# A change to a kernel

A Trainium2 kernel in Tile for eight cores. Each change is traced through the code before it is run; then its result is given, and at the end why.

## The inputs

From the reference program:

~~~python
kernel_name = 'mk_prb_d2_jaxref_r8_9c1601'
~~~

The reference program's inputs, by name, type and shape, before any split over the cores:

~~~text
L0_attn_hidden_states: bfloat16 [2, 1024, 256]
L0_attn_q_w: bfloat16 [256, 256]
L0_attn_q_b: bfloat16 [256]
L0_attn_k_w: bfloat16 [256, 256]
L0_attn_k_b: bfloat16 [256]
L0_attn_v_w: bfloat16 [256, 256]
L0_attn_v_b: bfloat16 [256]
L0_attn_o_w: bfloat16 [256, 256]
L0_attn_o_b: bfloat16 [256]
L0_ffn_W_up: bfloat16 [1024, 256]
L0_ffn_W_gate: bfloat16 [1024, 256]
L0_ffn_W_down: bfloat16 [256, 1024]
L1_attn_q_w: bfloat16 [256, 256]
L1_attn_k_w: bfloat16 [256, 256]
L1_attn_v_w: bfloat16 [256, 256]
L1_attn_q_b: bfloat16 [256]
L1_attn_k_b: bfloat16 [256]
L1_attn_v_b: bfloat16 [256]
L1_attn_out_w: bfloat16 [256, 256]
L1_attn_out_b: bfloat16 [256]
L1_ffn_SU_ug: bfloat16 [256]
L1_ffn_SU_dp: bfloat16 [1024]
L1_ffn_Wscale_ug: bfloat16 [2048]
L1_ffn_Wscale_dp: bfloat16 [256]
L1_ffn_W_up: bfloat16 [1024, 256]
L1_ffn_W_gate: bfloat16 [1024, 256]
L1_ffn_W_down: bfloat16 [256, 1024]
~~~

## The kernel

This version passes the check below.

~~~python
import ml_dtypes
import numpy as np
from concourse import mybir
import concourse.bass as bass
AF = mybir.ActivationFunctionType
OP = mybir.AluOpType
AX = mybir.AxisListType
BF = mybir.dt.bfloat16
F32 = mybir.dt.float32
ALL = ("core_a", "core_b", "hbm")
GROUPS = [list(range(8))]
def input_shard_spec():
    spec = {"L0_attn_hidden_states": ("core_a", ("core_b", "hbm"), None)}
    for n in ("L0_attn_q_w", "L0_attn_k_w", "L0_attn_v_w", "L0_attn_o_w",
              "L1_attn_q_w", "L1_attn_k_w", "L1_attn_v_w", "L1_attn_out_w",
              "L0_ffn_W_up", "L0_ffn_W_gate",
              "L1_ffn_W_up", "L1_ffn_W_gate", "L1_ffn_W_down"):
        spec[n] = (ALL, None)
    spec["L0_ffn_W_down"] = (None, ALL)
    spec["L1_ffn_Wscale_dp"] = (ALL,)
    return spec
def _hadamard(n):
    h = np.ones((1, 1), np.float32)
    while h.shape[0] < n:
        h = np.block([[h, h], [h, -h]])
    return h.astype(np.float32)
def kernel(tc, ins, outs):
    nc = tc.nc
    V, S, G, PE, SP = nc.vector, nc.scalar, nc.gpsimd, nc.tensor, nc.sync
    out = outs[0]
    of = out[:, :, :].flatten_outer_dims()
    p = np.arange(128)
    h128 = _hadamard(128)
    eye = np.eye(128, dtype=np.float32)
    blk = (p[:, None] // 16 == p[None, :] // 16).astype(np.float32)
    cst_a = nc.inline_tensor(np.concatenate([eye, -eye], 1).astype(ml_dtypes.bfloat16), name="cst_a")
    cst_b = nc.inline_tensor(np.concatenate([blk, h128, -h128], 1).astype(ml_dtypes.bfloat16), name="cst_b")
    inv = 1.0 / 10000.0 ** (np.arange(0, 16, 2, dtype=np.float32) / 16)
    ang = np.arange(1024, dtype=np.float32)[None, :] * inv[p % 8][:, None].astype(np.float32)
    sgn = np.where(p % 16 < 8, -1.0, 1.0)[:, None]
    rope = np.zeros((128, 4, 2, 256), np.float32)
    rope[:, :, 0, :] = np.cos(ang).reshape(128, 4, 256)
    rope[:, :, 1, :] = (np.sin(ang) * sgn).reshape(128, 4, 256)
    rope_d = nc.inline_tensor(rope.transpose(1, 0, 2, 3).copy(), name="rope_tab")
    ET = mybir.EngineType
    with tc.sbuf_pool(name="sb", bufs=1) as sb, \
            tc.manual_schedule(engines={ET.PE, ET.Activation, ET.DVE, ET.Pool, ET.SP}):
        def T(shape, dt, name):
            return sb.tile(shape, dt, name=name)
        def mm(o, l, r, first, last=False):
            PE.matmul(o, lhsT=l, rhs=r, start=first, stop=last, skip_group_check=True)
        def fl(ap):
            return ap.rearrange("p a b -> p (a b)")
        gshape = {"easum": [128, 8, 3], "e0": [128, 8, 8, 32], "e2u": [128, 8, 256], "e2g": [128, 8, 256],
                  "ekv": [128, 8, 34], "e2b": [128, 8, 256], "e1": [128, 12, 8, 32], "e3a": [128, 8, 512], "ek0": [128, 8, 256],
                  "ev": [128, 8, 512], "ek1": [128, 8, 256], "e3b": [128, 8, 256], "fin0": [128, 8, 256],
                  "fin1": [128, 8, 256]}
        gat = {n: T(sh, F32 if n in ("easum", "ekv") else BF, n) for n, sh in gshape.items()}
        cctx = tc.collective(replica_groups=GROUPS, shared_outs=[t[:] for t in gat.values()], sems=len(gat))
        cc = cctx.__enter__()
        gsem = dict(zip(gat, cc.sems))
        def bcast(n, src, pat="R p f -> S p R f"):
            cc.remote_dma_broadcast_einops(gat[n][:], src, remote_sem=gsem[n], repeat=pat)
            cc.wait_inc(gsem[n], 16, acquire=[gat[n][:]])
        u0 = T([128, 3, 256], BF, "u0")
        SP.dma_start(out=u0[:, 0, :], in_=ins["L0_ffn_W_up"][:, :])
        SP.dma_start(out=u0[:, 1, :], in_=ins["L0_ffn_W_gate"][:, :])
        SP.dma_start(out=u0[:, 2, :].rearrange("p (t e) -> p t e", t=2),
                     in_=ins["L0_ffn_W_down"][:, :].rearrange("(t p) e -> p t e", p=128))
        ca = T([128, 256], BF, "ca")
        SP.dma_start(out=ca[:], in_=cst_a[:, :])
        wn0 = T([128, 256], BF, "wn0")
        x = T([128, 2, 256], BF, "x")
        SP.dma_start(out=x[:], in_=ins["L0_attn_hidden_states"][0, :, :].rearrange("(t p) d -> p t d", p=128))
        for i, n in enumerate(("q", "k", "v", "o")):
            (SP, SP, G, G)[i].dma_start(out=wn0[32 * i:32 * i + 32, :], in_=ins[f"L0_attn_{n}_w"][:, :])
        cbm = T([128, 384], BF, "cbm")
        ident, nident = ca[:, 0:128], ca[:, 128:256]
        mask, had, nhad = cbm[:, 0:128], cbm[:, 128:256], cbm[:, 256:384]
        rowb = T([128, 8, 256], BF, "rowb")
        V.memset(rowb[:], 0.0)
        rows = {}
        for i, n in enumerate(("L0_attn_k_b", "L0_attn_v_b", "L0_attn_q_b", "L0_attn_o_b", "L1_attn_k_b",
                               "L1_attn_v_b", "L1_attn_q_b", "L1_attn_out_b")):
            rows[n] = rowb[:, i, :]
        def row_dma(n):
            SP.dma_start(out=rows[n][0:1, :], in_=ins[n][:].unsqueeze(0))
        wn1 = T([128, 256], BF, "wn1")
        for i, n in enumerate(("q", "k", "v", "out")):
            SP.dma_start(out=wn1[32 * i:32 * i + 32, :], in_=ins[f"L1_attn_{n}_w"][:, :])
        for n in ("L0_attn_k_b", "L0_attn_v_b", "L0_attn_q_b"):
            row_dma(n)
        pid_g = G.partition_id()
        brA = T([12, 128], BF, "brA")
        wsc = ins["L1_ffn_Wscale_ug"][:].rearrange("(a r p) -> a r p", a=2, r=8)
        G.dma_start(out=brA[0:2, :].unsqueeze(1), in_=wsc[:, bass.ds(pid_g, 1), :])
        u1 = T([128, 2, 256], BF, "u1")
        SP.dma_start(out=cbm[:], in_=cst_b[:, :])
        SP.dma_start(out=brA[2:4, :], in_=ins["L1_ffn_SU_ug"][:].rearrange("(t p) -> t p", t=2))
        SP.dma_start(out=brA[4:12, :], in_=ins["L1_ffn_SU_dp"][:].rearrange("(t p) -> t p", t=8))
        SP.dma_start(out=u1[:, 0, :], in_=ins["L1_ffn_W_up"][:, :])
        SP.dma_start(out=u1[:, 1, :], in_=ins["L1_ffn_W_gate"][:, :])
        for n in ("L0_attn_o_b", "L1_attn_k_b", "L1_attn_q_b", "L1_attn_v_b"):
            row_dma(n)
        pid_sp = SP.partition_id()
        cs = T([128, 2, 256], F32, "cs")
        pos = SP.snap(pid_sp % 4)
        SP.dma_start(out=cs[:].unsqueeze(0).rearrange("a p b c -> p a b c"),
                     in_=rope_d[bass.ds(pos, 1), :, :, :].rearrange("a p b c -> p a b c"))
        d1 = T([32, 1024], BF, "d1")
        SP.dma_start(out=d1[:], in_=ins["L1_ffn_W_down"][:, :])
        dsc = T([32, 1], BF, "dsc")
        SP.dma_start(out=dsc[:], in_=ins["L1_ffn_Wscale_dp"][:].unsqueeze(1))
        row_dma("L1_attn_out_b")
        wrm = T([128, 512], BF, "wrm")
        V.memset(wrm[:], 0.0)
        ones = T([128, 256], BF, "ones")
        V.memset(ones[:], 0.0)
        V.memset(ones[0:1, :], 1.0)
        rsw = T([128, 2, 256], BF, "rsw")
        V.memset(rsw[:], 0.0)
        onesf = T([128, 128], F32, "onesf")
        V.memset(onesf[:], 1.0)
        pwr = T([128, 2], F32, "pwr")
        V.memset(pwr[:], -0.5)
        epsc = T([128, 1], F32, "epsc")
        V.memset(epsc[:], 1e-6)
        va = T([128, 2, 2, 130], BF, "va")
        V.memset(va[:, :, :, 128:130], 1.0)
        pid_v = V.partition_id()
        b4 = V.snap((pid_v // 4) * 4)
        dum = T([128, 1], F32, "dum")
        S.activation(dum[:], epsc[:], AF.Exp)
        psa = tc.psum_pool(name="psa", bufs=1)
        pa = psa.__enter__()
        nps = [0]
        def PS(bank, shape, dt, name):
            nps[0] += 1
            return pa.tile(shape, dt, name=name, tag=f"p{nps[0]}", bufs=1, offset=2048 * bank)
        def warm(n, cols=512):
            w = PS(7, [128, 512], F32, "w")
            for _ in range(n):
                mm(w[:, 0:cols], wrm[:, 0:128], wrm[:, 0:cols], True, True)
        asum = T([128, 3], F32, "asum")
        ajunk = T([128, 3, 256], BF, "ajunk")
        for i in range(3):
            S.activation(ajunk[:, i, :], u0[:, i, :], AF.Abs, accum_out=asum[:, i:i + 1])
        easum = gat["easum"]
        bcast("easum", asum[:])
        def ln_stats(src, tag):
            mv = T([128, 2, 2], F32, f"mv{tag}")
            ve = T([128, 2], F32, f"ve{tag}")
            rs = T([128, 2], F32, f"rs{tag}")
            for t in range(2):
                st = T([128, 6], F32, f"st{tag}{t}")
                V.bn_stats(out=st[:], in_=src[:, t, :])
                V.bn_aggr(out=mv[:, t, :], in_=st[:])
                V.tensor_scalar(ve[:, t:t + 1], mv[:, t, 1:2], 1e-5, None, OP.add)
                G.tensor_tensor(rs[:, t:t + 1], ve[:, t:t + 1], pwr[:, 0:1], OP.pow)
            return mv, rs
        def ln_apply(src, mv, rs, tag):
            xn = T([128, 2, 256], BF, f"xn{tag}")
            xt = T([128, 2, 256], BF, f"xt{tag}")
            pt = [PS((3, 4)[kt], [128, 2, 128], BF, f"pt{tag}{kt}") for kt in range(2)]
            for t in range(2):
                V.tensor_scalar(xn[:, t, :], src[:, t, :], mv[:, t, 0:1], rs[:, t:t + 1], OP.subtract, OP.mult)
                for kt in range(2):
                    PE.transpose(pt[kt][:, t, :], xn[:, t, 128 * kt:128 * kt + 128], ident)
            S.copy(xt[:, 0, :], fl(pt[0][:]))
            V.tensor_copy(xt[:, 1, :], fl(pt[1][:]))
            return xt
        warm(8)
        pw0 = PS(0, [128, 2, 128], BF, "pw0")
        for kt in range(2):
            PE.transpose(pw0[:, kt, :], wn0[:, 128 * kt:128 * kt + 128], ident)
        wt0 = T([128, 256], BF, "wt0")
        S.copy(wt0[:], fl(pw0[:]))
        e0 = gat["e0"]
        bcast("e0", wt0[:].rearrange("p (a c) -> p a c", c=32), "R p a c -> S p a R c")
        e0v = e0[:].rearrange("p (k m) r c -> p k m (r c)", k=2)
        mv0, rs0 = ln_stats(x, "0")
        pas = PS(1, [128, 24], F32, "pas")
        mm(pas[:], onesf[:], fl(easum[:]), True, True)
        warm(5)
        tsum = T([128, 3], F32, "tsum")
        V.tensor_reduce(tsum[:], pas[:].rearrange("p (r c) -> p c r", c=3), AX.X, OP.add)
        scl = T([128, 3], F32, "scl")
        V.tensor_scalar(scl[:], tsum[:], 1.0 / 262144.0, 1e-8, OP.mult, OP.add)
        thr = T([128, 2, 3], F32, "thr")
        V.tensor_scalar(thr[:, 0, :], scl[:], 0.5, None, OP.mult)
        V.tensor_scalar(thr[:, 1, :], scl[:], -0.5, None, OP.mult)
        hs0 = thr[:, 0, 0:1]
        tq = T([128, 3, 2, 256], BF, "tq")
        wt2 = T([128, 3, 256], BF, "wt2")
        def quant(i, bank):
            V.tensor_scalar(tq[:, i, 0, :], u0[:, i, :], thr[:, 0, i:i + 1], None, OP.is_gt)
            V.tensor_scalar(tq[:, i, 1, :], u0[:, i, :], thr[:, 1, i:i + 1], None, OP.is_lt)
            pw2 = PS(bank, [128, 2, 128], F32, "pw2")
            for h in range(2):
                mm(pw2[:, h, :], tq[:, i, 0, 128 * h:128 * h + 128], ident, h == 0)
                mm(pw2[:, h, :], tq[:, i, 1, 128 * h:128 * h + 128], nident, False, True)
            S.copy(wt2[:, i, :], fl(pw2[:]))
            bcast(("e2u", "e2g", "e2b")[i], wt2[:, i, :])
        quant(0, 2)
        xt0 = ln_apply(x, mv0, rs0, "0")
        quant(1, 5)
        e2 = [gat["e2u"][:].rearrange("p r (k c) -> p r k c", k=2), gat["e2g"][:].rearrange("p r (k c) -> p r k c", k=2)]
        e2b = gat["e2b"]
        vb = T([128, 8, 16, 32], BF, "vb")
        V.memset(vb[:, :, :, 16:32], 0.0)
        V.memset(vb[:, :, :, 16:17], 1.0)
        pw1 = PS(0, [128, 2, 128], BF, "pw1")
        for kt in range(2):
            PE.transpose(pw1[:, kt, :], wn1[:, 128 * kt:128 * kt + 128], ident)
        wt1 = T([128, 2, 192], BF, "wt1")
        S.copy(wt1[:, :, 0:128], pw1[:])
        wsrc = pw1[:, :, 0:64].rearrange("p k (g a d) -> p k g a d", a=2, d=8)
        wsv = wt1[:, :, 128:192].rearrange("p k (g a d) -> p k g a d", a=2, d=8)
        for a in range(2):
            S.copy(wsv[:, :, :, a, :], wsrc[:, :, :, 1 - a, :])
        e1 = gat["e1"]
        e1v = e1[:].rearrange("p (k m) r c -> p k m (r c)", k=2)
        warm(2)
        h0 = T([128, 8, 256], BF, "h0")
        th = T([128, 4, 512], BF, "th")
        ta = T([128, 4, 512], BF, "ta")
        gg = T([128, 4, 512], BF, "gg")
        def ffn0_mm(i, fp, bank):
            pf = PS(bank, [128, 2, 256], F32, "pf")
            for f in range(2):
                for kt in range(2):
                    mm(pf[:, f, :], e2[i][:, 2 * fp + f, kt, :], xt0[:, kt, :], kt == 0 and f == 0, kt == 1)
            return pf
        def ffn0_up(fp, bank):
            pf = ffn0_mm(0, fp, bank)
            S.activation(th[:, fp, :], fl(pf[:]), AF.Tanh, scale=hs0)
            V.scalar_tensor_tensor(ta[:, fp, :], th[:, fp, :], 1.0, fl(pf[:]), OP.add, OP.mult)
        def ffn0_gate(fp, bank, eng):
            pf = ffn0_mm(1, fp, bank)
            S.activation(gg[:, fp, :], fl(pf[:]), AF.Copy, scale=cprod[:])
            eng.tensor_tensor(fl(h0[:, 2 * fp:2 * fp + 2, :]), ta[:, fp, :], gg[:, fp, :], OP.mult)
        pk = [PS((1, 5)[t], [128, 256], F32, f"pk{t}") for t in range(2)]
        pv0 = PS(3, [128, 2, 256], F32, "pv0")
        mk = T([128, 2, 256], F32, "mk")
        kp = T([128, 2, 256], BF, "kp")
        for t in range(2):
            mm(pk[t][:], ones[:, 0:128], rows["L0_attn_k_b"], True)
            for kt in range(2):
                mm(pk[t][:], xt0[:, kt, 128 * t:128 * t + 128], e0v[:, kt, 1, :], False, kt == 1)
            S.activation(mk[:, t, :], pk[t][:], AF.Relu, scale=-1.0)
            S.activation(mk[:, t, :], mk[:, t, :], AF.Exp, scale=-1.0)
            V.scalar_tensor_tensor(kp[:, t, :], pk[t][:], 0.0, mk[:, t, :], OP.max, OP.add)
        for t in range(2):
            mm(pv0[:, t, :], ones[:, 0:128], rows["L0_attn_v_b"], t == 0)
            for kt in range(2):
                mm(pv0[:, t, :], xt0[:, kt, 128 * t:128 * t + 128], e0v[:, kt, 2, :], False, kt == 1)
        S.copy(va[:, :, :, 0:128], pv0[:].rearrange("p t (m c) -> p t m c", m=2))
        ffn0_up(0, 2)
        pc = PS(1, [128, 2, 130], F32, "pc")
        for t in range(2):
            for m in range(2):
                mm(pc[:, m, :], kp[:, t, 128 * m:128 * m + 128], va[:, t, m, :], m == 0 and t == 0, t == 1)
        kvm = T([128, 2, 128], F32, "kvm")
        V.tensor_tensor(kvm[:], pc[:, :, 0:128], mask.unsqueeze(1).to_broadcast([128, 2, 128]), OP.mult)
        kvs = T([128, 2, 17], F32, "kvs")
        V.tensor_copy(kvs[:, :, 16:17], pc[:, :, 128:129])
        V.tensor_reduce(kvs[:, :, 0:16], kvm[:].rearrange("p m (h e) -> p m e h", h=8), AX.X, OP.add)
        ekv = gat["ekv"]
        bcast("ekv", fl(kvs[:]))
        ffn0_up(1, 0)
        cprod = T([128, 1], F32, "cprod")
        V.tensor_scalar(cprod[:], scl[:, 0:1], scl[:, 1:2], scl[:, 2:3], OP.mult, OP.mult)
        V.tensor_scalar(cprod[:], cprod[:], 0.5, None, OP.mult)
        pq = PS(4, [128, 2, 256], F32, "pq")
        for m in range(2):
            mm(pq[:, m, :], rows["L0_attn_q_b"][:, 128 * m:128 * m + 128], ones[:, :], m == 0)
            for kt in range(2):
                mm(pq[:, m, :], e0v[:, kt, 0, 128 * m:128 * m + 128], xt0[:, kt, :], False, kt == 1)
        mq = T([128, 2, 256], F32, "mq")
        qp = T([128, 2, 256], BF, "qp")
        S.activation(mq[:], pq[:], AF.Relu, scale=-1.0)
        S.activation(mq[:], mq[:], AF.Exp, scale=-1.0)
        V.scalar_tensor_tensor(fl(qp[:]), fl(pq[:]), 0.0, fl(mq[:]), OP.max, OP.add)
        ffn0_up(2, 5)
        quant(2, 7)
        bcast("e1", wt1[:].rearrange("p a (m c) -> p (a m) c", c=32), "R p a c -> S p a R c")
        kvt = T([128, 34], F32, "kvt")
        V.tensor_reduce(kvt[:], ekv[:, bass.ds(b4, 4), :].rearrange("p r f -> p f r"), AX.X, OP.add)
        kvtv = kvt[:].rearrange("p (m f) -> p m f", m=2)
        kbd = T([128, 2, 136], BF, "kbd")
        maskv = mask.rearrange("p (h e) -> p h e", h=8)
        for m in range(2):
            V.tensor_scalar(kbd[:, m, 128:136], maskv[:, :, 0], kvtv[:, m, 16:17], None, OP.mult)
            V.tensor_tensor(kbd[:, m, 0:128].rearrange("p (h e) -> p h e", h=8), maskv,
                            kvtv[:, m, 0:16].unsqueeze(1).to_broadcast([128, 8, 16]), OP.mult)
        ffn0_gate(0, 2, G)
        ffn0_up(3, 3)
        an = T([128, 2, 256], BF, "an")
        rz0 = T([128, 2, 2, 8], F32, "rz0")
        pn = []
        for t in range(2):
            pn.append(PS((1, 4)[t], [128, 2, 136], F32, f"pn{t}"))
            for m in range(2):
                mm(pn[t][:, m, :], qp[:, m, 128 * t:128 * t + 128], kbd[:, m, :], m == 0, True)
        ffn0_gate(1, 0, G)
        for t in range(2):
            V.tensor_scalar(rz0[:, t, :, :], pn[t][:, :, 128:136], 1e-6, None, OP.add)
        for t in range(2):
            V.reciprocal(rz0[:, t, :, :], rz0[:, t, :, :])
        for t in range(2):
            for m in range(2):
                V.tensor_tensor(an[:, t, 128 * m:128 * m + 128].rearrange("p (h e) -> p h e", h=8),
                                pn[t][:, m, 0:128].rearrange("p (h e) -> p h e", h=8),
                                rz0[:, t, m, :].unsqueeze(2).to_broadcast([128, 8, 16]), OP.mult)
        ffn0_gate(2, 2, V)
        y0 = PS(6, [128, 2, 256], F32, "y0")
        for t in range(2):
            mm(y0[:, t, :], ones[:, 0:128], rows["L0_attn_o_b"], t == 0)
            mm(y0[:, t, :], ident, x[:, t, :], False)
        pat = PS(1, [128, 2, 256], BF, "pat")
        for t in range(2):
            for m in range(2):
                PE.transpose(pat[:, m, 128 * t:128 * t + 128], an[:, t, 128 * m:128 * m + 128], ident)
        ffn0_gate(3, 5, V)
        at0 = T([128, 2, 256], BF, "at0")
        S.copy(at0[:], pat[:])
        for f in range(4):
            for t in range(2):
                mm(y0[:, t, :], h0[:, f, 128 * t:128 * t + 128], e2b[:, f, :], False)
        for t in range(2):
            for m in range(2):
                mm(y0[:, t, :], at0[:, m, 128 * t:128 * t + 128], e0v[:, m, 3, :], False)
        for f in range(4, 8):
            for t in range(2):
                mm(y0[:, t, :], h0[:, f, 128 * t:128 * t + 128], e2b[:, f, :], False, f == 7)
        pcb = PS(7, [128, 12], BF, "pcb")
        PE.transpose(pcb[:], brA[:], ident[0:12, 0:12])
        cb = T([128, 12], F32, "cb")
        S.copy(cb[:], pcb[:])
        su_ug, su_dp = cb[:, 2:4], cb[:, 4:12]
        du = T([128, 2, 128], BF, "du")
        for i in range(2):
            G.tensor_scalar(du[:, i, :], ident, cb[:, i:i + 1], (1.0 / 32.0, 1.0 / 16.0)[i], OP.mult, OP.mult)
        for i, n in enumerate(("L1_attn_k_b", "L1_attn_q_b")):
            for a in range(2):
                G.tensor_copy(rsw[0:1, i, :].rearrange("p (g a d) -> p g a d", a=2, d=8)[:, :, a, :],
                              rows[n][0:1, :].rearrange("p (g a d) -> p g a d", a=2, d=8)[:, :, 1 - a, :])
        par = T([128, 2], F32, "par")
        pm = mask.rearrange("p (a b) -> p a b", b=32)
        mv1, rs1 = ln_stats(y0, "1")
        for e in range(2):
            V.tensor_reduce(par[:, e:e + 1], pm[:, :, 16 * e:16 * e + 1].rearrange("p a b -> p (a b)"), AX.X, OP.max)
        pu1 = PS(0, [128, 4, 128], F32, "pu1")
        for i in range(2):
            for kt in range(2):
                mm(pu1[:, 2 * i + kt, :], u1[:, i, 128 * kt:128 * kt + 128], du[:, i, :], i == 0 and kt == 0, True)
        ut = T([128, 4, 128], BF, "ut")
        S.copy(ut[:], pu1[:])
        utv = ut[:].rearrange("p (i k) c -> p i k c", i=2)
        ph1 = PS(2, [128, 2, 2, 128], F32, "ph1")
        for k2 in range(2):
            for kt in range(2):
                mm(ph1[:, :, k2, :], nhad if (k2 == 1 and kt == 1) else had, utv[:, :, kt, :], k2 == 0 and kt == 0, kt == 1)
        wt3 = T([128, 2, 2, 128], BF, "wt3")
        for k2 in range(2):
            S.activation(wt3[:, :, k2, :], ph1[:, :, k2, :], AF.Copy, scale=su_ug[:, k2:k2 + 1])
        e3a = gat["e3a"]
        e3av = e3a[:].rearrange("p r (i k c) -> p r i k c", i=2, k=2)
        bcast("e3a", wt3[:].rearrange("p a b c -> p (a b c)"))
        x1 = T([128, 2, 256], F32, "x1")
        warm(4)
        xt1 = ln_apply(y0, mv1, rs1, "1")
        kT = T([128, 2, 256], BF, "kT")
        qT = T([128, 2, 256], BF, "qT")
        ek = [gat["ek0"], gat["ek1"]]
        ev = gat["ev"]
        def proj(pp, mi, n, m):
            bs = (rows[n], rsw[:, 1 - mi, :])
            for j, mm_ in enumerate((mi, mi + 4)):
                mm(pp[:, j, :], bs[j][:, 128 * m:128 * m + 128], ones[:, :], j == 0)
                for kt in range(2):
                    mm(pp[:, j, :], e1v[:, kt, mm_, 128 * m:128 * m + 128], xt1[:, kt, :], False, kt == 1)
        def ropes(dst, pp, m):
            ra = sb.tile([128, 2, 256], F32, name="ra", tag="ra", bufs=2)
            V.tensor_tensor(ra[:], pp[:], cs[:], OP.mult)
            V.tensor_tensor(dst[:, m, :], ra[:, 0, :], ra[:, 1, :], OP.add)
        qm = T([128, 2, 2, 2, 128], BF, "qm")
        def qmask(m):
            for e in range(2):
                V.tensor_scalar(qm[:, m, :, e, :], qT[:, m, :].rearrange("p (t c) -> p t c", t=2), par[:, e:e + 1], None, OP.mult)
        S.copy(x1[:], y0[:])
        pk0 = PS(0, [128, 2, 256], F32, "pk0")
        proj(pk0, 1, "L1_attn_k_b", 0)
        ropes(kT, pk0, 0)
        bcast("ek0", kT[:, 0, :])
        pv = PS(1, [128, 2, 256], F32, "pv")
        for t in range(2):
            mm(pv[:, t, :], ones[:, 0:128], rows["L1_attn_v_b"], t == 0)
            for kt in range(2):
                mm(pv[:, t, :], xt1[:, kt, 128 * t:128 * t + 128], e1v[:, kt, 2, :], False, kt == 1)
        vn = T([128, 2, 256], BF, "vn")
        S.copy(vn[:], pv[:])
        ev = gat["ev"]
        bcast("ev", fl(vn[:]))
        pq0 = PS(2, [128, 2, 256], F32, "pq0")
        proj(pq0, 0, "L1_attn_q_b", 0)
        ropes(qT, pq0, 0)
        qmask(0)
        h1 = T([128, 8, 256], BF, "h1")
        th1 = T([128, 8, 256], BF, "th1")
        gt1 = T([128, 8, 256], BF, "gt1")
        pgs = []
        def ffn1_gate(h, bank):
            pf = PS(bank, [128, 2, 256], F32, "pg")
            for f in range(2):
                for kt in range(2):
                    mm(pf[:, f, :], e3av[:, 2 * h + f, 1, kt, :], xt1[:, kt, :], kt == 0 and f == 0, kt == 1)
            S.activation(fl(th1[:, 2 * h:2 * h + 2, :]), fl(pf[:]), AF.Tanh, scale=0.5)
            pgs.append(pf)
        def ffn1_silu(h):
            V.scalar_tensor_tensor(fl(gt1[:, 2 * h:2 * h + 2, :]), fl(th1[:, 2 * h:2 * h + 2, :]), 1.0, fl(pgs[h][:]), OP.add, OP.mult)
        kb = [T([128, 4, 2, 128], BF, f"kb{m}") for m in range(2)]
        def kcopy(m):
            V.tensor_copy(kb[m][:].rearrange("p r t c -> p r (t c)"), ek[m][:, bass.ds(b4, 4), :])
        def vcopy():
            for t in range(2):
                V.tensor_copy(vb[:].rearrange("p (r t) h c -> p r t h c", t=2)[:, :, t, :, 0:16],
                              ev[:, bass.ds(b4, 4), 256 * t:256 * t + 256].rearrange("p r (h c) -> p r h c", h=16))
        ffn1_gate(0, 3)
        ffn1_gate(1, 6)
        ffn1_silu(0)
        kcopy(0)
        ffn1_silu(1)
        pk1 = PS(4, [128, 2, 256], F32, "pk1")
        proj(pk1, 1, "L1_attn_k_b", 1)
        ffn1_gate(2, 5)
        ffn1_gate(3, 7)
        ropes(kT, pk1, 1)
        bcast("ek1", kT[:, 1, :])
        y1 = None
        pus = [None] * 4
        def ffn1_up(f):
            h = f // 2
            if f % 2 == 0:
                pus[h] = PS(7, [128, 2, 256], F32, "pu")
            for kt in range(2):
                mm(pus[h][:, f % 2, :], e3av[:, f, 0, kt, :], xt1[:, kt, :], kt == 0 and f % 2 == 0, kt == 1)
            if f % 2 == 1:
                V.tensor_tensor(h1[:, 2 * h:2 * h + 2, :], gt1[:, 2 * h:2 * h + 2, :], pus[h][:], OP.mult)
        dt_ = T([128, 256], BF, "dt_")
        def down_weights():
            dscf = T([32, 1], F32, "dscf")
            V.tensor_scalar(dscf[:], dsc[:], 1.0 / 32.0, None, OP.mult)
            d1s = T([32, 1024], BF, "d1s")
            V.tensor_scalar(d1s[:], d1[:], dscf[:], None, OP.mult)
            pd1 = PS(7, [128, 8, 32], BF, "pd1")
            for t in range(8):
                PE.transpose(pd1[:, t, :], d1s[:, 128 * t:128 * t + 128], ident[0:32, 0:32])
            V.tensor_copy(dt_[:], fl(pd1[:]))
        def down_hadamard():
            ph2 = PS(7, [128, 256], F32, "ph2")
            mm(ph2[:], had, dt_[:], True, True)
            wa = T([128, 256], F32, "wa")
            wb = T([128, 256], F32, "wb")
            V.tensor_copy(wa[:], ph2[:])
            src, dst = wa, wb
            for g in (1, 2, 4):
                sv = src[:].rearrange("p (a b c) -> p a b c", b=2, c=32 * g)
                dv = dst[:].rearrange("p (a b c) -> p a b c", b=2, c=32 * g)
                V.tensor_tensor(dv[:, :, 0, :], sv[:, :, 0, :], sv[:, :, 1, :], OP.add)
                V.tensor_tensor(dv[:, :, 1, :], sv[:, :, 0, :], sv[:, :, 1, :], OP.subtract)
                src, dst = dst, src
            wt4 = T([128, 8, 32], BF, "wt4")
            V.tensor_tensor(wt4[:], src[:].rearrange("p (t c) -> p t c", t=8),
                            su_dp.unsqueeze(2).to_broadcast([128, 8, 32]), OP.mult)
            bcast("e3b", fl(wt4[:]))
        e3b = gat["e3b"]
        e3bv = e3b[:].rearrange("p r (t c) -> p r t c", t=8)
        def ffn1_down(i):
            nonlocal y1
            if i == 0:
                y1 = PS(6, [128, 2, 256], F32, "y1")
                for t in range(2):
                    mm(y1[:, t, :], ones[:, 0:128], rows["L1_attn_out_b"], t == 0)
                return
            f = i - 1
            for t in range(2):
                mm(y1[:, t, :], h1[:, f, 128 * t:128 * t + 128], e3bv[:, :, f, :], False)
        pq1 = [None]
        def q1(j):
            if j == 0:
                pq1[0] = PS(7, [128, 2, 256], F32, "pq1")
            bs = (rows["L1_attn_q_b"], rsw[:, 1, :])
            mm(pq1[0][:, j, :], bs[j][:, 128:256], ones[:, :], j == 0)
            for kt in range(2):
                mm(pq1[0][:, j, :], e1v[:, kt, 4 * j, 128:256], xt1[:, kt, :], False, kt == 1)
            if j == 1:
                ropes(qT, pq1[0], 1)
                qmask(1)
                kcopy(1)
        fin = [gat["fin0"], gat["fin1"]]
        chunks = [(qt, m, jp, kp2) for qt in range(2) for m in range(2) for jp in range(2) for kp2 in range(4)]
        prs = [None] * 32
        po = {}
        def scores(ci):
            qt, m, jp, kp2 = chunks[ci]
            s = PS(2 * (ci % 2), [128, 2, 2, 256], F32, "s")
            for kt in range(2):
                for j in range(2):
                    r0 = 32 * (2 * jp + j)
                    mm(s[:, j, kt, :], kb[m][r0:r0 + 32, kp2, kt, :],
                       qm[r0:r0 + 32, m, qt, :, :].rearrange("p a b -> p (a b)"), kt == 0, True)
            prs[ci] = sb.tile([128, 2, 2, 2, 128], BF, name="pr", tag="pr", bufs=7)
            S.activation(prs[ci][:].rearrange("p a b c d -> p (a b c d)"),
                         s[:].rearrange("p a b c -> p (a b c)"), AF.Exp, scale=0.25)
        def values(ci):
            qt, m, jp, kp2 = chunks[ci]
            if jp == 0 and kp2 == 0:
                po[qt, m] = PS(4 + m, [128, 2, 128], F32, "po")
            for kt in range(2):
                for j in range(2):
                    for e in range(2):
                        c = 2 * j + e
                        mm(po[qt, m][32 * c:32 * c + 32, jp, :], vb[:, 2 * kp2 + kt, 8 * m + 4 * jp + c, :],
                           prs[ci][:, j, kt, e, :], jp == 0 and kp2 == 0 and kt == 0, kp2 == 3 and kt == 1)
        ost = {}
        def norm_a(qt, m):
            o = T([128, 2, 128], BF, f"oT{qt}{m}")
            (S.copy if qt == 1 and m == 1 else V.tensor_copy)(o[:], po[qt, m][:])
            ost[qt, m] = o
        def norm_b(qt, m):
            pt = PS(4 + m, [128, 2, 4, 32], BF, "pto")
            for g in range(2):
                PE.transpose(pt[:, g, :, :].rearrange("p a b -> p (a b)"), ost[qt, m][:, g, :], ident)
            rz = T([128, 2, 4], F32, f"rz{qt}{m}")
            V.reciprocal(rz[:], pt[:, :, :, 16])
            on = T([128, 2, 4, 16], BF, f"on{qt}{m}")
            V.tensor_tensor(on[:], pt[:, :, :, 0:16], rz[:].unsqueeze(3).to_broadcast([128, 2, 4, 16]), OP.mult)
            ost[qt, m] = on
        def norm_c(qt, m):
            pt = PS(4 + m, [128, 128], BF, "ptc")
            PE.transpose(pt[:], ost[qt, m][:].rearrange("p a b c -> p (a b c)"), ident)
            ot = T([128, 128], BF, f"ot{qt}{m}")
            V.tensor_copy(ot[:], pt[:])
            ost[qt, m] = ot
        def norm_d(qt, m):
            mm(y1[:, qt, :], ost[qt, m][:], e1v[:, m, 3, :], False, m == 1)
        def store(qt):
            res = T([128, 256], BF, f"res{qt}")
            V.tensor_tensor(res[:], y1[:, qt, :], x1[:, qt, :], OP.add)
            bcast(f"fin{qt}", res[:])
            SP.dma_start(out=of.rearrange("(r t p) d -> t p r d", t=2, p=128)[qt], in_=fin[qt][:])
        side = {i: [] for i in range(32)}
        side[1].append(lambda: ffn1_silu(2))
        side[2].append(lambda: ffn1_silu(3))
        side[3].append(lambda: q1(0))
        side[4].append(lambda: q1(1))
        for f in range(8):
            side[5 + f].append(lambda f=f: ffn1_up(f))
        side[14].append(down_weights)
        side[15].append(down_hadamard)
        for i in range(9):
            side[18 + i].append(lambda i=i: ffn1_down(i))
        LAG = 4
        for k, (qt, m) in enumerate(((0, 0), (0, 1), (1, 0))):
            c0 = 8 * k + 7 + LAG
            for d, fn in ((0, norm_a), (1, norm_b), (2, norm_c)):
                side[c0 + d].append(lambda fn=fn, qt=qt, m=m: fn(qt, m))
        side[27] += [lambda: norm_d(0, 0), lambda: norm_d(0, 1), lambda: store(0)]
        side[29].append(lambda: norm_d(1, 0))
        for ci in range(32):
            scores(ci)
            if ci == 3:
                vcopy()
            if ci >= LAG:
                values(ci - LAG)
            for fn in side[ci]:
                fn()
        for ci in range(32 - LAG, 32):
            values(ci)
        for fn in (norm_a, norm_b, norm_c, norm_d):
            fn(1, 1)
        store(1)
        psa.__exit__(None, None, None)
        cctx.__exit__(None, None, None)
~~~

## The check

Each version is built for the chip and then run in the instruction-level simulator with its race detector on. The run must end, and the outputs must be finite and agree with the reference within bounds. A version can fail by a data race, a semaphore race, a deadlock, NaN or inf, wrong values, a read of memory that it has not written, or a refusal by the build. The simulator fills memory that was never written with NaN and refuses most reads of bytes that still belong to an earlier tile. Tile gives a tile its slot at its first write; tiles of one tag take their slots in the order in which the code first writes them, while other ready work may be reordered; a deadlock over slots is found when the kernel is built.

## Change 1, to the kernel above

~~~diff
--- before.py
+++ after.py
@@ -90,11 +90,8 @@
             SP.dma_start(out=wn1[32 * i:32 * i + 32, :], in_=ins[f"L1_attn_{n}_w"][:, :])
         for n in ("L0_attn_k_b", "L0_attn_v_b", "L0_attn_q_b"):
             row_dma(n)
-        pid_g = G.partition_id()
+        u1 = T([128, 2, 256], BF, "u1")
         brA = T([12, 128], BF, "brA")
-        wsc = ins["L1_ffn_Wscale_ug"][:].rearrange("(a r p) -> a r p", a=2, r=8)
-        G.dma_start(out=brA[0:2, :].unsqueeze(1), in_=wsc[:, bass.ds(pid_g, 1), :])
-        u1 = T([128, 2, 256], BF, "u1")
         SP.dma_start(out=cbm[:], in_=cst_b[:, :])
         SP.dma_start(out=brA[2:4, :], in_=ins["L1_ffn_SU_ug"][:].rearrange("(t p) -> t p", t=2))
         SP.dma_start(out=brA[4:12, :], in_=ins["L1_ffn_SU_dp"][:].rearrange("(t p) -> t p", t=8))
@@ -204,11 +201,15 @@
         quant(0, 2)
         xt0 = ln_apply(x, mv0, rs0, "0")
         quant(1, 5)
+        quant(2, 1)
+        vb = T([128, 8, 16, 32], BF, "vb")
+        G.memset(vb[:, :, :, 16:32], 0.0)
+        G.memset(vb[:, :, :, 16:17], 1.0)
+        pid_g = G.partition_id()
+        wsc = ins["L1_ffn_Wscale_ug"][:].rearrange("(a r p) -> a r p", a=2, r=8)
+        G.dma_start(out=brA[0:2, :].unsqueeze(1), in_=wsc[:, bass.ds(pid_g, 1), :])
         e2 = [gat["e2u"][:].rearrange("p r (k c) -> p r k c", k=2), gat["e2g"][:].rearrange("p r (k c) -> p r k c", k=2)]
         e2b = gat["e2b"]
-        vb = T([128, 8, 16, 32], BF, "vb")
-        V.memset(vb[:, :, :, 16:32], 0.0)
-        V.memset(vb[:, :, :, 16:17], 1.0)
         pw1 = PS(0, [128, 2, 128], BF, "pw1")
         for kt in range(2):
             PE.transpose(pw1[:, kt, :], wn1[:, 128 * kt:128 * kt + 128], ident)
@@ -282,57 +283,7 @@
         S.activation(mq[:], mq[:], AF.Exp, scale=-1.0)
         V.scalar_tensor_tensor(fl(qp[:]), fl(pq[:]), 0.0, fl(mq[:]), OP.max, OP.add)
         ffn0_up(2, 5)
-        quant(2, 7)
         bcast("e1", wt1[:].rearrange("p a (m c) -> p (a m) c", c=32), "R p a c -> S p a R c")
-        kvt = T([128, 34], F32, "kvt")
-        V.tensor_reduce(kvt[:], ekv[:, bass.ds(b4, 4), :].rearrange("p r f -> p f r"), AX.X, OP.add)
-        kvtv = kvt[:].rearrange("p (m f) -> p m f", m=2)
-        kbd = T([128, 2, 136], BF, "kbd")
-        maskv = mask.rearrange("p (h e) -> p h e", h=8)
-        for m in range(2):
-            V.tensor_scalar(kbd[:, m, 128:136], maskv[:, :, 0], kvtv[:, m, 16:17], None, OP.mult)
-            V.tensor_tensor(kbd[:, m, 0:128].rearrange("p (h e) -> p h e", h=8), maskv,
-                            kvtv[:, m, 0:16].unsqueeze(1).to_broadcast([128, 8, 16]), OP.mult)
-        ffn0_gate(0, 2, G)
-        ffn0_up(3, 3)
-        an = T([128, 2, 256], BF, "an")
-        rz0 = T([128, 2, 2, 8], F32, "rz0")
-        pn = []
-        for t in range(2):
-            pn.append(PS((1, 4)[t], [128, 2, 136], F32, f"pn{t}"))
-            for m in range(2):
-                mm(pn[t][:, m, :], qp[:, m, 128 * t:128 * t + 128], kbd[:, m, :], m == 0, True)
-        ffn0_gate(1, 0, G)
-        for t in range(2):
-            V.tensor_scalar(rz0[:, t, :, :], pn[t][:, :, 128:136], 1e-6, None, OP.add)
-        for t in range(2):
-            V.reciprocal(rz0[:, t, :, :], rz0[:, t, :, :])
-        for t in range(2):
-            for m in range(2):
-                V.tensor_tensor(an[:, t, 128 * m:128 * m + 128].rearrange("p (h e) -> p h e", h=8),
-                                pn[t][:, m, 0:128].rearrange("p (h e) -> p h e", h=8),
-                                rz0[:, t, m, :].unsqueeze(2).to_broadcast([128, 8, 16]), OP.mult)
-        ffn0_gate(2, 2, V)
-        y0 = PS(6, [128, 2, 256], F32, "y0")
-        for t in range(2):
-            mm(y0[:, t, :], ones[:, 0:128], rows["L0_attn_o_b"], t == 0)
-            mm(y0[:, t, :], ident, x[:, t, :], False)
-        pat = PS(1, [128, 2, 256], BF, "pat")
-        for t in range(2):
-            for m in range(2):
-                PE.transpose(pat[:, m, 128 * t:128 * t + 128], an[:, t, 128 * m:128 * m + 128], ident)
-        ffn0_gate(3, 5, V)
-        at0 = T([128, 2, 256], BF, "at0")
-        S.copy(at0[:], pat[:])
-        for f in range(4):
-            for t in range(2):
-                mm(y0[:, t, :], h0[:, f, 128 * t:128 * t + 128], e2b[:, f, :], False)
-        for t in range(2):
-            for m in range(2):
-                mm(y0[:, t, :], at0[:, m, 128 * t:128 * t + 128], e0v[:, m, 3, :], False)
-        for f in range(4, 8):
-            for t in range(2):
-                mm(y0[:, t, :], h0[:, f, 128 * t:128 * t + 128], e2b[:, f, :], False, f == 7)
         pcb = PS(7, [128, 12], BF, "pcb")
         PE.transpose(pcb[:], brA[:], ident[0:12, 0:12])
         cb = T([128, 12], F32, "cb")
@@ -345,18 +296,67 @@
             for a in range(2):
                 G.tensor_copy(rsw[0:1, i, :].rearrange("p (g a d) -> p g a d", a=2, d=8)[:, :, a, :],
                               rows[n][0:1, :].rearrange("p (g a d) -> p g a d", a=2, d=8)[:, :, 1 - a, :])
+        ffn0_up(3, 3)
+        ffn0_gate(0, 2, G)
+        ffn0_gate(1, 0, G)
+        kvt = T([128, 34], F32, "kvt")
+        V.tensor_reduce(kvt[:], ekv[:, bass.ds(b4, 4), :].rearrange("p r f -> p f r"), AX.X, OP.add)
+        kvtv = kvt[:].rearrange("p (m f) -> p m f", m=2)
+        kbd = T([128, 2, 136], BF, "kbd")
+        maskv = mask.rearrange("p (h e) -> p h e", h=8)
+        for m in range(2):
+            V.tensor_scalar(kbd[:, m, 128:136], maskv[:, :, 0], kvtv[:, m, 16:17], None, OP.mult)
+            V.tensor_tensor(kbd[:, m, 0:128].rearrange("p (h e) -> p h e", h=8), maskv,
+                            kvtv[:, m, 0:16].unsqueeze(1).to_broadcast([128, 8, 16]), OP.mult)
+        an = T([128, 2, 256], BF, "an")
+        rz0 = T([128, 2, 2, 8], F32, "rz0")
+        pn = []
+        for t in range(2):
+            pn.append(PS((1, 4)[t], [128, 2, 136], F32, f"pn{t}"))
+            for m in range(2):
+                mm(pn[t][:, m, :], qp[:, m, 128 * t:128 * t + 128], kbd[:, m, :], m == 0, True)
+        for t in range(2):
+            V.tensor_scalar(rz0[:, t, :, :], pn[t][:, :, 128:136], 1e-6, None, OP.add)
+        for t in range(2):
+            V.reciprocal(rz0[:, t, :, :], rz0[:, t, :, :])
+        for t in range(2):
+            for m in range(2):
+                V.tensor_tensor(an[:, t, 128 * m:128 * m + 128].rearrange("p (h e) -> p h e", h=8),
+                                pn[t][:, m, 0:128].rearrange("p (h e) -> p h e", h=8),
+                                rz0[:, t, m, :].unsqueeze(2).to_broadcast([128, 8, 16]), OP.mult)
+        ffn0_gate(2, 5, V)
+        ffn0_gate(3, 3, V)
+        y0 = PS(6, [128, 2, 256], F32, "y0")
+        for t in range(2):
+            mm(y0[:, t, :], ones[:, 0:128], rows["L0_attn_o_b"], t == 0)
+            mm(y0[:, t, :], ident, x[:, t, :], False)
+        pat = PS(1, [128, 2, 256], BF, "pat")
+        for t in range(2):
+            for m in range(2):
+                PE.transpose(pat[:, m, 128 * t:128 * t + 128], an[:, t, 128 * m:128 * m + 128], ident)
+        at0 = T([128, 2, 256], BF, "at0")
+        S.copy(at0[:], pat[:])
+        for f in range(4):
+            for t in range(2):
+                mm(y0[:, t, :], h0[:, f, 128 * t:128 * t + 128], e2b[:, f, :], False)
+        for t in range(2):
+            for m in range(2):
+                mm(y0[:, t, :], at0[:, m, 128 * t:128 * t + 128], e0v[:, m, 3, :], False)
+        pu1 = PS(0, [128, 4, 128], F32, "pu1")
+        for i in range(2):
+            for kt in range(2):
+                mm(pu1[:, 2 * i + kt, :], u1[:, i, 128 * kt:128 * kt + 128], du[:, i, :], i == 0 and kt == 0, True)
+        ut = T([128, 4, 128], BF, "ut")
+        S.copy(ut[:], pu1[:])
+        utv = ut[:].rearrange("p (i k) c -> p i k c", i=2)
+        for f in range(4, 8):
+            for t in range(2):
+                mm(y0[:, t, :], h0[:, f, 128 * t:128 * t + 128], e2b[:, f, :], False, f == 7)
         par = T([128, 2], F32, "par")
         pm = mask.rearrange("p (a b) -> p a b", b=32)
         mv1, rs1 = ln_stats(y0, "1")
         for e in range(2):
             V.tensor_reduce(par[:, e:e + 1], pm[:, :, 16 * e:16 * e + 1].rearrange("p a b -> p (a b)"), AX.X, OP.max)
-        pu1 = PS(0, [128, 4, 128], F32, "pu1")
-        for i in range(2):
-            for kt in range(2):
-                mm(pu1[:, 2 * i + kt, :], u1[:, i, 128 * kt:128 * kt + 128], du[:, i, :], i == 0 and kt == 0, True)
-        ut = T([128, 4, 128], BF, "ut")
-        S.copy(ut[:], pu1[:])
-        utv = ut[:].rearrange("p (i k) c -> p i k c", i=2)
         ph1 = PS(2, [128, 2, 2, 128], F32, "ph1")
         for k2 in range(2):
             for kt in range(2):
@@ -550,34 +550,36 @@
             V.tensor_tensor(res[:], y1[:, qt, :], x1[:, qt, :], OP.add)
             bcast(f"fin{qt}", res[:])
             SP.dma_start(out=of.rearrange("(r t p) d -> t p r d", t=2, p=128)[qt], in_=fin[qt][:])
-        side = {i: [] for i in range(32)}
-        side[1].append(lambda: ffn1_silu(2))
+        side = {i: [] for i in range(34)}
+        side[1] += [lambda: q1(0), lambda: q1(1), lambda: ffn1_silu(2)]
         side[2].append(lambda: ffn1_silu(3))
-        side[3].append(lambda: q1(0))
-        side[4].append(lambda: q1(1))
+        side[3].append(down_weights)
+        side[5].append(down_hadamard)
         for f in range(8):
-            side[5 + f].append(lambda f=f: ffn1_up(f))
-        side[14].append(down_weights)
-        side[15].append(down_hadamard)
+            side[7 + 2 * (f // 2)].append(lambda f=f: ffn1_up(f))
         for i in range(9):
-            side[18 + i].append(lambda i=i: ffn1_down(i))
-        LAG = 4
+            side[17 + 2 * (i // 2)].append(lambda i=i: ffn1_down(i))
         for k, (qt, m) in enumerate(((0, 0), (0, 1), (1, 0))):
-            c0 = 8 * k + 7 + LAG
-            for d, fn in ((0, norm_a), (1, norm_b), (2, norm_c)):
+            c0 = 8 * k + 12
+            for d, fn in ((0, norm_a), (1, norm_b), (3, norm_c)):
                 side[c0 + d].append(lambda fn=fn, qt=qt, m=m: fn(qt, m))
-        side[27] += [lambda: norm_d(0, 0), lambda: norm_d(0, 1), lambda: store(0)]
-        side[29].append(lambda: norm_d(1, 0))
+        side[25] += [lambda: norm_d(0, 0), lambda: norm_d(0, 1), lambda: store(0)]
         for ci in range(32):
             scores(ci)
             if ci == 3:
                 vcopy()
-            if ci >= LAG:
-                values(ci - LAG)
+            if ci % 2 == 0 and ci >= 4:
+                if ci >= 6:
+                    values(ci - 5)
+                values(ci - 4)
             for fn in side[ci]:
                 fn()
-        for ci in range(32 - LAG, 32):
+            if ci % 2 == 1 and ci > 2:
+                warm(1, 256 if 7 <= ci <= 25 and ci != 15 else 512)
+        for ci in range(27, 32):
             values(ci)
+            if ci == 28:
+                norm_d(1, 0)
         for fn in (norm_a, norm_b, norm_c, norm_d):
             fn(1, 1)
         store(1)
~~~

### Trace

1. The diff, in order.
- Hunk 1: `u1` is named before `brA`; `pid_g`, `wsc` and the Pool DMA into `brA[0:2]` leave this place.
- Hunk 2: `quant(2, 1)` (bank 1, gather `e2b`) is added; the `vb` memsets go from V to G; the `brA[0:2]` DMA reappears.
- Hunk 3: `quant(2, 7)` goes; the `kvt`/`kbd`/`pn`/`an`/`y0` block is cut from here.
- Hunk 4: that block returns after the `cb`, `du` and `rsw` work. `ffn0_up(3,3)` and gates 0 and 1 precede it; gates 2 and 3 now use banks 5 and 3. `pu1` (bank 0) sits inside the `y0` accumulation.
- Hunk 5: the side table is rebuilt. `q1(0)`, `q1(1)` and `ffn1_silu(2)` are at 1, `ffn1_silu(3)` at 2, down work at 3 and 5, ups at 7 to 13, downs at 17 to 25. Values are batched, and `warm` on bank 7 follows odd trips.

2. Hunk 1 and the moved DMA. Who writes `brA` before `PE.transpose(pcb[:], brA[:], ...)`? SP fills rows 2:12 early. G fills rows 0:2 after `quant(2, 1)`, still ahead of the transpose in code, so the tracked read waits for it. `pid_g` is defined directly before `wsc` is indexed.

3. `vb` memsets on G: SBUF destination, bf16, legal for Pool. The second overlaps the first on column 16, and Tile supplies the wait between them. `vcopy` writes columns 0:16 and PE reads the whole later; Tile supplies those waits.

4. `quant(2, 1)`: bank 1 held `pas`, whose only read is the `tsum` reduce, earlier in V order. Afterwards `pk[0]` takes bank 1, behind the `S.copy(wt2[:, 2, :], ...)` evacuation, earlier in S order. The inputs `u0[:, 2, :]` and `thr` exist. Each gather has its own semaphore and all cores run one order, so sending `e2b` before `e1` cannot cross two counts.

5. Banks in the moved layer 0 block.
- Bank 7: `pcb` follows `warm(2)`, which has no reader.
- Bank 3: `ffn0_up(3,3)` follows `pv0`, copied into `va`; gate 3 then follows up 3, read by its Tanh and its V op.
- Bank 2: gate 0 follows up 0, already read.
- Bank 0: gate 1 follows up 1; `pu1` follows gate 1, read by the `gg` activation.
- Bank 5: gate 2 follows up 2.
- Banks 1 and 4: `pn` follows `pc` and `pq`; `pat` follows `pn[0]`, read by the `an` products.
No old tile here has a reader placed after the new tile's first write.

6. Does `pu1` with start disturb `y0`? The Trainium skill's PSUM page limits the clearing of written bits to the bank of the output. `pu1` is in bank 0 and `y0` in bank 6, so the later `y0` matmuls still add. `du` comes from G, whose queue has `cb` and the sources of its sends, all earlier, to wait for. Closed.

7. Banks entering the attention loop. `ffn1_gate(0, 3)`, `ffn1_gate(1, 6)`, `ffn1_gate(2, 5)`, `ffn1_gate(3, 7)` append to `pgs`, so `pgs[3]` is the tile at offset 2048*7. Silu 0 and 1 are issued before the loop. Silu 2 and 3 are left to the side table.

8. Trip ci=0: `scores(0)` in banks 0 and 1; `side[0]` is empty. Trip ci=1: `scores(1)` in banks 2 and 3, whose old tiles `pq0` and `pgs[0]` have been read. Then `side[1]` runs `q1(0)`, which does `pq1[0] = PS(7, [128, 2, 256], F32, "pq1")` and writes it with start. Is bank 7 free? Its holder is `pgs[3]`. Its Tanh read is issued, but its last reader is `V.scalar_tensor_tensor(... fl(pgs[h][:]), OP.add, OP.mult)` for h=3, which comes at `side[2]`.

9. In the passing code silu(3) was at 2 and `q1(0)` at 3, so the read preceded the reuse. Now the reuse comes first. V order in the new code is: `ropes(qT, pq1[0], 1)`, `qmask(1)`, `kcopy(1)`, silu(2), then silu(3). PE order is: q1 matmuls, `scores(2)` and on.

10. Could reordering rescue this? `tc.manual_schedule` names PE, Activation, DVE, Pool and SP, so each queue keeps code order. A tile's release depends on all its accessors, so `pgs[3]` is released only after silu(3). The first `q1(0)` matmul on PE waits for that release. Silu(3) stands on V behind `ropes`, which reads `pq1` and waits for the same PE matmuls. The cycle is PE q1 → release of `pgs[3]` → V silu(3) → V ropes → PE q1. No core or timing opens it. A distinct tag does not separate them either, since the offset puts both tiles on the same 2048 bytes.

11. Could it show otherwise? If the release were not enforced, silu(3) would read bytes now owned by `pq1`, a stale-tile read. The release rule covers all accessors, so the wait cycle comes first.

12. The rest of the loop, briefly.
- Values: ci=4 runs 0; ci=6 runs 1 and 2; ci=16 runs 11 and 12; ci=30 runs 25 and 26; the tail runs 27 to 31. Each chunk is used once.
- `pr` has 7 buffers. Before the values of ci=6, chunks 1 to 6 are live, which is 6.
- `norm_a(0,0)` at 12 follows `values(7)`. `po[1,0]` in bank 4 starts at ci=20, after `norm_c(0,0)` at 15. `norm_a(0,1)` at 20 follows `values(15)`. `po[1,1]` in bank 5 starts at ci=28, after `norm_c(0,1)` at 23.
- `norm_a(1,0)` at 28 follows `values(23)`; `norm_c` is at 31, before `norm_d(1, 0)` in the tail.
- Bank 7: down weights at 3, the Hadamard at 5 and each up pair are evacuated by V within their own trip, ahead of the next `warm` in code. Downs 0 to 8 end at 25, before the `norm_d` calls and `store(0)` of that trip.

13. Weighing. One fault was found: bank 7 is claimed by `pq1` while `pgs[3]` still has a reader queued behind `pq1`'s own consumer on V. It holds on every schedule. The expected failure is a slot deadlock, reported at build; a refused stale-tile read is the lesser alternative.

Verdict before the run: it deadlocks (chance of passing: 3 in 100).

### Result

The version deadlocked.

~~~text
concourse.bass_interp.DeadlockException: Deadlock detected!
Tile pq1_621 (needed by I-622, InstMatmult from kernel.py::51) is waiting for a slot of tag 'p45' of pool 'psa' (bufs=1); live tiles on the bytes of that tag's free slots: pg_595.
If tiles on the same bytes must be live at the same time, give one of them other bytes, for example with offset= or a larger ring window.
Core 0, ins I-623, InstMatmult from kernel.py::51 deadlocked waiting for instruction I-622, InstMatmult from kernel.py::51 to start in instruction I-623
Core 0, ins I-624, InstMatmult from kernel.py::51 deadlocked waiting for instruction I-623, InstMatmult from kernel.py::51 to start in instruction I-624
Core 0, ins I-629, InstTensorTensor from kernel.py::385 deadlocked waiting for instruction I-624, InstMatmult from kernel.py::51 to complete in instruction I-629
Core 0, ins I-629, InstTensorTensor from kernel.py::385 deadlocked waiting for instruction I-627, InstMatmult from kernel.py::51 to complete in instruction I-629
Core 0, ins I-630, InstTensorTensor from kernel.py::386 deadlocked waiting for instruction I-629, InstTensorTensor from concourse/kernels/
~~~

## Trying a fix

Steps 8 to 10 found it. `pq1_621`, tag 'p45', first written by I-622, waits for bytes of `pg_595`, which is `pgs[3]` in bank 7; I-629 is the `ropes` multiply. The cut message omits silu(3). Reading bank 7 before `q1(0)` keeps the early projection; silu(2) needs only bank 5.

~~~diff
--- before.py
+++ after.py
@@ -552,6 +552,6 @@
             SP.dma_start(out=of.rearrange("(r t p) d -> t p r d", t=2, p=128)[qt], in_=fin[qt][:])
         side = {i: [] for i in range(34)}
-        side[1] += [lambda: q1(0), lambda: q1(1), lambda: ffn1_silu(2)]
-        side[2].append(lambda: ffn1_silu(3))
+        side[1] += [lambda: ffn1_silu(3), lambda: q1(0), lambda: q1(1)]
+        side[2].append(lambda: ffn1_silu(2))
         side[3].append(down_weights)
         side[5].append(down_hadamard)
~~~

With silu(3) ahead of `ropes` on V, its only waits are for gate matmuls and a Tanh issued before the loop, so bank 7 frees. Silu(2) at trip 2 precedes `po[0, 1]` taking bank 5 at trip 12 and the ups at trip 7. At most six `pr` tiles are live before each value batch, within 7 buffers. The remaining risk is a later fault in the rebuilt loop that this deadlock hid; the recount of banks 4 to 7 shows none. Chance of passing: 90 in 100.

The patched version passed the check.

The run confirms that issuing silu 3 before `q1(0)` removes the slot wait and that the loop passes, though not on a chip. It cures the fault; q1's `ropes` gives up its place ahead of silu 3 and silu 2 moves to trip 2. A place before the loop would also serve.

## Why change 1 failed

The deciding rule comes from Tile's release stage: a tile's bytes pass on only after all its accessors, and they are compared as bytes, although each tile has its own tag. `tc.manual_schedule` leaves no freedom to move the late reader forward. Before the change, silu 3 in `side[2]` preceded `q1(0)` in `side[3]`, so on V it stood ahead of q1's `ropes`; the change put it behind `ropes`, which waits for the q1 matmuls that need bank 7.

On a chip. The build stops while the instructions are being ordered, so no program exists and nothing reaches a chip.

The trace in hindsight. The verdict was right, and steps 8 to 10 decided it. Step 1 is loose in one place: "`warm` on bank 7 follows odd trips" does not hold for trip 1, since the code asks `ci % 2 == 1 and ci > 2`; the first is trip 3. This did not touch the verdict. Recounted and correct in step 12: values 1 and 2 at ci=6, 11 and 12 at ci=16, 25 and 26 at ci=30, and six live `pr` tiles of 7. Step 11's alternative, a stale-tile read, is settled by the message in favour of the wait. The steps that closed the other moved banks agree with the passing run of the patched version, which keeps those moves.

To carry over. When a change moves work between slots of a hand-ordered schedule with PSUM tiles pinned by `offset=`, list for each bank the last use of the old tile and check that it does not wait, through data or through its place in an engine's queue, for the first write of the new one. A use issued before that write meets this; a later one can also do so, but not behind a consumer of the new tile on the same engine.
